# A change to a kernel

A Trainium2 kernel in Tile. Each change is traced through the code before it is run; then its result is given, and at the end why.

## The inputs

From the reference program:

~~~python
kernel_name = 'mk_conv_preact_d2_conv_nhwc256_1cafa3'
def setup_inputs(seed: int = 0):
    np.random.seed(seed)
    _w = jnp.asarray
    def _rec_inputs():
        import jax
        import jax.numpy as jnp
        _gk = jax.random.key(seed)
        x = -0.0003929 + 0.9999 * jax.random.normal(jax.random.fold_in(_gk, 1), (16, 64, 64, 256), jnp.float32)
        return x
    x = _rec_inputs()
    def _L0_conv_setup():
        import jax, jax.numpy as jnp
        import numpy as np
        HEADS = 8
        DIM_HEAD = 32
        SCALE = DIM_HEAD ** (-0.5)
        key = jax.random.key(seed)
        k1, k2, k3 = jax.random.split(key, 3)
        B, H, W, C = (16, 64, 64, 256)
        hidden = HEADS * DIM_HEAD
        x = jax.random.normal(k1, (B, H, W, C), dtype=jnp.float32)
        w_qkv = jax.random.normal(k2, (C, 3 * hidden), dtype=jnp.float32) * (1.0 / np.sqrt(C))
        w_out = jax.random.normal(k3, (hidden, C), dtype=jnp.float32) * (1.0 / np.sqrt(hidden))
        return {'x': x, 'w_qkv': w_qkv, 'w_out': w_out}
    _L0_conv_all = _L0_conv_setup()
    _L0_conv_in = {k: v for k, v in _L0_conv_all.items() if k in ('w_qkv', 'w_out', )}
    del _L0_conv_all
    def _L1_conv_setup():
        import jax, jax.numpy as jnp
        import numpy as np
        KSZ = 7
        HEADS, HS = (8, 32)
        F = HEADS * HS
        def _unfold(x, k):
            p = (k - 1) // 2
            B, H, W, C = x.shape
            xp = jnp.pad(x, ((0, 0), (p, p), (p, p), (0, 0)))
            pats = [xp[:, i:i + H, j:j + W, :] for i in range(k) for j in range(k)]
            return jnp.stack(pats, axis=-1)
        key = jax.random.key(seed)
        ks = jax.random.split(key, 8)
        B, H, W, C = (2, 64, 64, 256)
        s = 1.0 / np.sqrt(C).astype(np.float32)
        return {'x': jax.random.normal(ks[0], (B, H, W, C), jnp.float32), 'Wq': jax.random.normal(ks[1], (C, F), jnp.float32) * s, 'bq': jnp.zeros((F,), jnp.float32), 'Wk': jax.random.normal(ks[2], (C, F), jnp.float32) * s, 'bk': jnp.zeros((F,), jnp.float32), 'Wv': jax.random.normal(ks[3], (C, F), jnp.float32) * s, 'bv': jnp.zeros((F,), jnp.float32), 'emb0': jax.random.normal(ks[4], (F // 2, KSZ, 1), jnp.float32), 'emb1': jax.random.normal(ks[5], (F // 2, 1, KSZ), jnp.float32)}
    _L1_conv_all = _L1_conv_setup()
    _L1_conv_in = {k: v for k, v in _L1_conv_all.items() if k in ('Wq', 'bq', 'Wk', 'bk', 'Wv', 'bv', 'emb0', 'emb1', )}
    del _L1_conv_all
    return {
        "x": x,
        "L0_conv_w_qkv": _L0_conv_in["w_qkv"],
        "L0_conv_w_out": _L0_conv_in["w_out"],
        "L1_conv_Wq": _L1_conv_in["Wq"],
        "L1_conv_bq": _L1_conv_in["bq"],
        "L1_conv_Wk": _L1_conv_in["Wk"],
        "L1_conv_bk": _L1_conv_in["bk"],
        "L1_conv_Wv": _L1_conv_in["Wv"],
        "L1_conv_bv": _L1_conv_in["bv"],
        "L1_conv_emb0": _L1_conv_in["emb0"],
        "L1_conv_emb1": _L1_conv_in["emb1"],
    }
~~~

## The kernel

This version passes the check below. Parts that the changes do not touch are left out, as marked.

~~~python
from contextlib import ExitStack
import numpy as np
import concourse.bass as bass
import concourse.tile as tile
from concourse import mybir
from concourse._compat import with_exitstack
from concourse.masks import make_identity
F32 = mybir.dt.float32
BF16 = mybir.dt.bfloat16
I32 = mybir.dt.int32
AF = mybir.ActivationFunctionType
ALU = mybir.AluOpType
AX = mybir.AxisListType
PSUM = bass.MemoryType.PSUM
DRAM = bass.MemoryType.DRAM
P = 128
W = 64
C = 256
HEADS, HD = 8, 32
NS = 8
NT = W * W
KS, PAD = 7, 3
WP = 72
NB = WP // 8
WIN = 8 + 2 * PAD
NCH = WIN // 2 * WIN
RING = 16
SLOTS = 2 * RING + KS - 1
BIG = 1e30
SCALE = HD**-0.5
ORDERED = {mybir.EngineType.PE, mybir.EngineType.Activation, mybir.EngineType.DVE, mybir.EngineType.SP}
# ... lines 32 to 41 stand in the diff
C_COLS = 768
def shape_constants():
    p = np.arange(P)
    c = np.zeros((P, C_COLS), np.float32)
    c[:, C_GRP : C_GRP + P] = (p[:, None] // 8 == p[None, :] // 8) / 8.0
    slot = p % 64
    r = np.arange(RING)
    off = (slot[:, None] - r[None, :]) % RING
    for hg in range(2):
        dyn = (slot >= 32 + 16 * hg) & (slot < 48 + 16 * hg)
        sel = (off[:, :, None] == np.arange(KS)) & dyn[:, None, None]
        c[:, C_DSEL + 112 * hg : C_DSEL + 112 * (hg + 1)] = sel.reshape(P, -1)
        c[:, C_RING + 16 * hg : C_RING + 16 * (hg + 1)] = np.where(dyn[:, None] & (off >= KS), -BIG, 0)
        stat = (slot >= 32) & ~dyn
        far = (slot[:, None] - np.arange(W)[None, :]) % RING >= KS
        c[:, C_STAT + 64 * hg : C_STAT + 64 * (hg + 1)] = np.where(stat[:, None] & far, -BIG, 0)
    for pl in range(2):
        head = 2 * pl + p // 64
        c[:, C_HSEL + 128 * pl : C_HSEL + 128 * (pl + 1)] = p[:, None] // HD == head[None, :]
    rr, cc = np.divmod(np.arange(WP * WP), WP)
# ... lines 62 to 70 stand in the diff
        self.tc, self.nc, self.cp, self.io = tc, nc, cp, io
        cpk = io["cpk"]
        def tile_of(shape, name):
            return cp.tile(shape, F32, tag=name, name=name)
        self.ident = ident = tile_of([P, P], "ident")
        make_identity(nc, ident)
        self.grp = tile_of([P, P], "grp")
        nc.sync.dma_start(self.grp, cpk[:, C_GRP : C_GRP + P])
        self.wqkv_sb = tile_of([P, 2, 3 * C], "wqkv")
        self.wout_sb = tile_of([P, 2, C], "wout")
        for dst, src in ((self.wqkv_sb, "w_qkv"), (self.wout_sb, "w_out")):
            nc.sync.dma_start(dst, io[src].rearrange("(k p) f -> p k f", p=P))
        self.bk_sb = tile_of([P, 2], "bk")
        nc.sync.dma_start(self.bk_sb, io["bk"].rearrange("(k p) -> p k", p=P), allow_slow_non_contiguous=True)
        self.bv_sb = tile_of([P, C], "bv")
        nc.sync.dma_start(self.bv_sb, io["bv"].partition_broadcast(P))
        self.ctx_bd = [tile_of([P, P], f"ctxbd{i}") for i in range(2)]
        self.blockdiag = tile_of([P, P], "blockdiag")
        nc.gpsimd.memset(self.blockdiag, 0.0)
        for h in range(4):
# ... lines 91 to 111 stand in the diff
                    nc.vector.tensor_copy(emb_bd[rows, hg, :KS, h], emb_sb[rows, hg])
                emb = emb_bd[:, hg].rearrange("p a b -> p (a b)")
                pt = psum(f"wqT{hg}")
                for k in range(2):
                    nc.tensor.transpose(pt[:, k * P : (k + 1) * P], wq_sb[:, k, hg * P : (hg + 1) * P], self.ident)
                nc.vector.tensor_copy(wqT[:, hg], pt[:, :C])
                for k in range(2):
                    pe = psum(f"we{hg}{k}")
                    nc.tensor.matmul(pe[:, :32], wqT[:, hg, k * P : (k + 1) * P], emb, start=True, stop=True)
                    nc.vector.tensor_copy(self.wpos[:, k, 32 * hg : 32 * hg + 32], pe[:, :32])
                pb = psum(f"be{hg}")
                nc.tensor.matmul(pb[:32, :1], emb, self.biases[:, 2 + hg : 3 + hg], start=True, stop=True)
                for a in range(2):
                    p0 = 64 * a + 32 * hg
                    nc.vector.tensor_copy(self.biases[p0 : p0 + 32, 4:5], pb[:32, :1])
    def residues(self, psum):
        tc, nc, cp, io, ident = self.tc, self.nc, self.cp, self.io, self.ident
        cpk = io["cpk"]
        def tile_of(shape, name):
            return cp.tile(shape, F32, tag=name, name=name)
        self.wk_sb = tile_of([P, 2, C], "wk")
        self.wv_sb = tile_of([P, 2, C], "wv")
        for dst, src in ((self.wk_sb, "wk"), (self.wv_sb, "wv")):
# ... lines 135 to 141 left out
        with tc.tile_pool(name="setup", bufs=1) as sp:
            wq_sb = sp.tile([P, 2, C], F32, tag="wq", name="wq_sb")
# ... lines 144 to 150 left out
            emb_sb = sp.tile([P, 2, KS], F32, tag="emb", name="emb_sb")
            nc.sync.dma_start(emb_sb[:, 0], io["emb0"].rearrange("p a b -> p (a b)"))
            nc.sync.dma_start(emb_sb[:, 1], io["emb1"].rearrange("p a b -> p (a b)"))
            emb_bd = sp.tile([P, 2, 4, KS], F32, tag="embbd", name="emb_bd")
# ... lines 155 to 157 left out
            wqT = sp.tile([P, 2, C], F32, tag="wqT", name="wqT")
# ... lines 159 to 194 left out
                    be = sp.tile([P, KS], F32, tag="be", name=f"be{hg}{pl}_sb")
# ... lines 196 to 215 left out
        for _ in self.group_steps(stats, eps, small, psum, name, result):
# ... lines 217 to 229 left out
        mean = small.tile([P, 2], F32, tag="gnm", name=f"gnm{name}")
# ... lines 231 to 240 left out
        rstd = small.tile([P, 2], F32, tag="gnr", name=f"gnr{name}")
# ... lines 242 to 256 left out
        for hg in range(2):
# ... lines 258 to 265 left out
        for hg in range(2):
# ... lines 267 to 275 left out
        for hg in range(2):
            nc.vector.tensor_tensor(self.ctx_bd[hg], pxs[hg][:, :P], self.blockdiag, ALU.mult)
        for hg in range(2):
# ... lines 279 to 296 left out
    def values(self, s, xn, pv, v4):
        nc = self.nc
        pv = pv.rearrange("p a (t c) -> p (a t) c", c=C)
        for t in range(4):
            n0 = s * 512 + t * P
            for k in range(2):
                nc.tensor.matmul(pv[:, t], xn[:, k, n0 : n0 + P], self.wv_sb[:, k], start=(k == 0), stop=(k == 1))
        v4 = v4.rearrange("p (t c) -> p t c", c=C)
        nc.vector.tensor_tensor(v4, pv, self.bv_sb.unsqueeze(1).to_broadcast([P, 4, C]), ALU.add)
        return v4
def attention_fast(tc, io, ok):
    nc = tc.nc
    with ExitStack() as ctx:
        cp = ctx.enter_context(tc.tile_pool(name="cp", bufs=1))
        ps = ctx.enter_context(tc.tile_pool(name="ps", bufs=1, space=PSUM))
        double = [ps.tile([P, 2, 512], F32, tag=f"pd{i}", name=f"pd{i}") for i in range(2)]
        single = [ps.tile([P, 512], F32, tag=f"ps{i}", name=f"ps{i}") for i in range(4)]
        turn = [0, 0]
        def psum2():
            turn[0] += 1
            return double[turn[0] % 2]
# ... lines 318 to 358 stand in the diff
        wk = w2
        bias = cp.tile([P, 5], F32, tag="bias", name="bias")
        bv = cp.tile([P, C], F32, tag="bvn", name="bvn")
        ones = cp.tile([P, HD], F32, tag="ones", name="ones")
        nc.gpsimd.memset(ones, 1.0)
        zb = cp.tile([P, P], BF16, tag="zb", name="zb")
        nc.gpsimd.memset(zb, 0.0)
        tops = cp.tile([P, 32], F32, tag="tops", name="tops")
        others = cp.tile([P, 32], F32, tag="others", name="others")
        nc.gpsimd.memset(tops, 0.0)
        nc.gpsimd.memset(others, 0.0)
        work = ctx.enter_context(tc.tile_pool(name="work", bufs=4))
        tail = ctx.enter_context(tc.tile_pool(name="tail", bufs=1))
        sums = ctx.enter_context(tc.tile_pool(name="sums", bufs=3))
        vwin = ctx.enter_context(tc.tile_pool(name="vwin", bufs=2))
        small = ctx.enter_context(tc.tile_pool(name="small", bufs=2))
        def work_tile(name):
            return work.tile([P, 1024], F32, tag="work", name=name)
        def window(name):
            return vwin.tile([P, 2 * NB * P], F32, tag="vw", name=name)
        def watch(total, x, w):
            nc.gpsimd.tensor_tensor(total[:, :w], total[:, :w], x, ALU.add)
        def strip(s):
            return slice(s * 512, (s + 1) * 512)
        def halves(b):
            return [img[0][0], img[1][b % 2]], [img[0][1], img[1][1 - b % 2]]
        def load_half(b, k):
            x = halves(b)[0][k]
            for s in ORDER:
                nc.sync.dma_start(x[:, strip(s)], xc[b, :, k, strip(s)])
        def load_tokens(b, q):
            t = window(f"xtok{b}_{q}")[:, : 8 * (C + 1)].rearrange("p (t c) -> p t c", c=C + 1)
# ... lines 391 to 393 left out
        def strip_stats(st, x, k, s):
            nc.vector.bn_stats(st[:, k, s], x[k][:, strip(s)])
        def stats_tile(name):
            return small.tile([P, 2, NS, 6], F32, tag="st", bufs=1, name=name)
        def normalise(xn, x, mean, rstd, s):
# ... lines 399 to 415 stand in the diff
            def first(p):
                return ORDER[p // 2] * 512 + (p % 2) * 2 * P
            def queries_keys(p):
                ps = psum2()
                for t in range(2):
                    n0 = first(p) + t * P
                    for k in range(2):
                        nc.tensor.matmul(
                            ps[:, t], xn[k][:, n0 : n0 + P], n.wqkv_sb[:, k, : 2 * C], start=(k == 0), stop=(k == 1)
                        )
                e = work_tile(f"eq{b}_{p}").rearrange("p (t c) -> p t c", t=2)
# ... lines 427 to 446 left out
            def transposed(p):
# ... lines 448 to 453 left out
                dst = qq[:, :, first(p) : first(p) + 2 * P]
                src = pt.rearrange("p (g c) -> p g c", g=2)
                if p % 2:
                    nc.scalar.copy(dst, src)
                else:
                    nc.vector.tensor_copy(dst, src)
            for p in range(16 + 1):
                if p < 16:
                    if p % 2 == 0 and p // 2 + 1 < NS and p // 2 + 1 >= ready:
                        normalise(xn, x, mean, rstd, ORDER[p // 2 + 1])
                    eq[p] = queries_keys(p)
                if p == 1:
                    mu = n.spread(mean, lambda name: other[1], small, f"{b}")
                if 1 <= p <= 16:
                    context(p - 1)
                    if p % 4 == 0 and p // 4 + 1 < 4:
                        xtok[p // 4 + 1] = load_tokens(b, p // 4 + 1)
                if p >= 2:
                    transposed(p - 2)
            r = small.tile([P, 2, 1], F32, tag="krz", name=f"krz{b}")
            z = small.tile([P, 2, 1], F32, tag="kz", name=f"kz{b}")
            cc = work_tile(f"cc{b}")[:, : 2 * C].rearrange("p (a c) -> p a c", c=C)
            for hg in range(2):
                nc.vector.reciprocal(r[:, hg], pc[hg][:, C : C + 1])
                nc.vector.scalar_tensor_tensor(cc[:, hg], pc[hg][:, :C], r[:, hg], mu, ALU.mult, ALU.subtract)
            transposed(15)
            cT = work_tile(f"cT{b}")[:, :512].rearrange("p (a c) -> p a c", c=P)
            n.output_weights(cc, rstd, bank, cT, w2, f"{b}")
            for hg in range(2):
                nc.vector.tensor_copy(z[:, hg], pc[hg][:, C : C + 1])
            watch(tops, r.rearrange("p a b -> p (a b)"), 2)
# ... lines 485 to 505 stand in the diff
        def scale(to, w, rstd):
            for k in range(2):
                nc.vector.tensor_scalar(to[:, k], w[:, k], rstd[:, k : k + 1], None, ALU.mult)
        def fold_bias(mean, weights, columns, psum):
            for i in columns:
                for a in range(2):
                    half = slice(64 * a, 64 * a + 64)
                    for k in range(2):
                        w = weights[:, k] if i == 4 else weights[:, k, P * (i % 2) + 64 * a : P * (i % 2) + 64 * a + 64]
                        nc.tensor.matmul(psum[half, i : i + 1], w, mean[:, k : k + 1], start=(k == 0), stop=(k == 1))
            span = slice(columns[0], columns[-1] + 1)
            nc.vector.tensor_tensor(bias[:, span], n.biases[:, span], psum[:, span], ALU.subtract)
        def evacuate(i, dst, src, bias):
            if i:
                nc.scalar.activation(dst, src, AF.Identity, bias=bias)
            else:
                nc.vector.tensor_scalar(dst, src, bias, None, ALU.add)
        def placed(a, hg):
            return a.rearrange("p (r w) -> p r w", w=W) if hg == 0 else a.rearrange("p (w r) -> p r w", r=W)
        def positional_products(i, x, pair):
            for k in range(2):
                for a in range(2):
                    nc.tensor.matmul(
                        single[i][64 * a : 64 * a + 64],
                        wpos[:, k],
                        x[k][:, strip(pair[a])],
                        start=(k == 0),
                        stop=(k == 1),
                    )
        def positional(i, pair):
            for a in range(2):
                for hg in range(2):
                    rows = slice(64 * a + 32 * hg, 64 * a + 32 * hg + 32)
# ... lines 539 to 553 stand in the diff
                p0 = 64 * (h % 2) + 32
                row = pos[hg][0, RING, h]
                src = bass.AP(row.tensor, row.offset, [[4 * W, RING], [SLOTS * 4 * W, W], [1, W]])
                nc.sync.dma_start(qq[p0 + RING * hg : p0 + RING * hg + RING, h // 2], src)
                nc.sync.dma_start(qq[p0 + RING * (1 - hg) : p0 + RING * (1 - hg) + RING, h // 2], io["ring"])
        def values(b, s, x):
            pv, _ = banks()
            v4 = work_tile(f"v4_{b}_{s}").rearrange("p (t c) -> p t c", c=C)
            for i in range(2):
                pi = pv[i].rearrange("p (t c) -> p t c", c=C)
                for t in range(2):
                    n0 = s * 512 + (2 * i + t) * P
                    for k in range(2):
                        nc.tensor.matmul(pi[:, t], x[k][:, n0 : n0 + P], wv[:, k], start=(k == 0), stop=(k == 1))
            for i in range(2):
# ... lines 569 to 588 stand in the diff
                    for a in range(2):
                        for k in range(2):
                            nc.tensor.matmul(
                                ps[a],
                                wgt[:, k, hg * P : (hg + 1) * P],
                                x[k][:, strip(pair[a])],
                                start=(k == 0),
                                stop=(k == 1),
                            )
                    for a in range(2):
                        for h in range(4):
                            rows = slice(h * HD, (h + 1) * HD)
                            d0 = 64 * (h % 2)
                            for u, p0, m, w, view in pieces(pair[a]):
                                src = view(ps[a][rows])
                                if what:
# ... lines 605 to 621 stand in the diff
            def by_row(a):
                return a.rearrange("p (r w) -> p r w", w=16) if hg == 0 else a.rearrange("p (w r) -> p r w", r=16)
            def moved(a):
                return a if hg == 0 else a.rearrange("p r w -> p w r")
            def rows_of(a, r0, r1):
                if hg == 0:
                    return a.rearrange("p (h n) -> p h n", h=4)[:, :, 16 * r0 : 16 * r1]
                return a.rearrange("p (x r) -> p x r", r=16)[:, :, r0:r1]
            def scores(t, c):
                ps = psum2()
                lo, hi = span(c)
                r0, r1 = lo - 8 * c + 2 * PAD, hi - 8 * c + 2 * PAD
                for pl in range(2):
                    for e, u, w0, w1 in ((0, 2 * t, 0, 10), (1, 2 * t + 1, 0, 16), (0, 2 * t + 2, 10, 16)):
                        for ab in range(2):
                            rows = slice(64 * ab, 64 * ab + 64)
# ... lines 638 to 669 left out
            def weighted(t, c, e, z, vw):
# ... lines 671 to 692 left out
                for i in range(2):
                    a, m = max(lo, 32 * i), min(hi, 32 * i + 32)
                    for h in range(4 if a < m else 0):
# ... lines 696 to 698 left out
                        else:
                            src = z[:, x0, 16 * (a - lo) : 16 * (m - lo)]
# ... lines 701 to 707 left out
            def finish(t):
# ... lines 709 to 718 left out
                watch(others, rc[:, 0], 32)
                watch(tops, rc[:, 1], 32)
                rz = r.rearrange("p (r j w) -> p j r w", j=2, w=8)
                pv = pv.rearrange("p j (r w) -> p j r w", w=8) if hg == 0 else pv.rearrange("p j (w r) -> p j r w", w=8)
                for j in range(2):
                    nc.vector.tensor_tensor(pv[:, j], pv[:, j], rz[:, j], ALU.mult)
                    add = pv[:, j]
                    w0 = 16 * t + 8 * j
                    for s in (2 * t + j, (2 * t + j + 1) % NS):
                        for _, p0, m, w, view in pieces(s):
# ... lines 729 to 735 stand in the diff
                new = None
                if step < len(groups):
                    i, g = groups[step]
                    new = (i, g, [])
                    for c in range(2 * g, min(2 * g + 2, NB)):
# ... lines 741 to 746 stand in the diff
                    i, g, es = held
                    for c, e, z in es:
                        weighted(UNITS[i], c, e, z, vw[i])
                    if g == 4:
                        vw.pop(i)
                        if i + 2 < 4:
                            vw[i + 2] = load_window(b, hg, UNITS[i + 2])
# ... lines 754 to 783 stand in the diff
                pairs = [ORDER[i : i + 2] for i in range(0, NS, 2)]
                positional_products(0, x, pairs[0])
                pb = bank("fold")
                fold_bias(mean, wpos, (4,), pb)
                scale(wv, wv, rstd)
# ... lines 789 to 792 left out
                pv = bank("foldv")
# ... lines 794 to 799 left out
                for i, s in enumerate(KEYED):
                    values(b, s, x)
                    if i == 1:
                        scale(wk, wk, rstd)
                        scale(wq, wq, rstd)
                    if i == 3:
                        load_rings(0)
                pb = bank("fold2")
                fold_bias(mean, wk, (0, 1), pb)
# ... lines 809 to 818 stand in the diff
                    for s in ((3,), (4, 5), (6, 7), (1, 2, 0))[i]:
                        nc.sync.dma_start(out[b, :, hg, strip(s)], y[hg][:, strip(s)])
                def between0(i, g):
                    if more and i == 0 and g == 0:
                        load_weights(wv, "wv")
                    if g == 4:
# ... lines 825 to 838 stand in the diff
                    if g == 4:
                        if more and i >= 2:
                            xtok[i - 2] = load_tokens(b + 1, i - 2)
# ... lines 842 to 847 stand in the diff
                    if i == 2 and g == 0:
                        steps = n.group_steps(st, 1e-5, small, next_bank, f"0_{b + 1}", gn)
                    if i == 2 and g < 3:
# ... lines 851 to 857 stand in the diff
                nc.vector.tensor_reduce(m[:, i : i + 1], total, AX.X, ALU.add)
            nc.vector.tensor_reduce(m[:, 3:4], m[:, :3], AX.X, ALU.add)
            pm = bank("range_t")
            nc.tensor.transpose(pm[:1, :P], m[:, 3:4], n.ident)
            worst = small.tile([1, 1], F32, tag="worst", name="worst")
            nc.vector.tensor_reduce(worst, pm[:1, :P], AX.X, ALU.add)
            nc.vector.tensor_scalar(ok, worst, 1e30, None, ALU.is_le)
def attention_general(tc, io):
    nc = tc.nc
    with ExitStack() as ctx:
        cp = ctx.enter_context(tc.tile_pool(name="gcp", bufs=1))
# ... lines 869 to 879 left out
        kaug = [cp.tile([P, WP, WP], F32, tag=f"kaug{i}", name=f"kaug{i}") for i in range(2)]
# ... lines 881 to 884 left out
        xc, xt, out, v = io["xc"], io["xt"], io["out"], io["vimg"]
        with tc.tile_pool(name="gzeros", bufs=1) as zp:
            zero = zp.tile([WP, WP * C // 4], F32, tag="zero", name="gzero")
# ... lines 888 to 890 left out
        B = xc.shape[0]
        x = cp.tile([P, 2, NT], F32, tag="gx", name="gx")
        xn = cp.tile([P, 2, NT], F32, tag="gxn", name="gxn")
        qk = cp.tile([P, 2, NT], F32, tag="gqk", name="gqk")
        w2 = cp.tile([P, 2, C], F32, tag="gw2", name="gw2")
        work = ctx.enter_context(tc.tile_pool(name="gwork", bufs=4))
        win = ctx.enter_context(tc.tile_pool(name="gwin", bufs=1))
        tok = ctx.enter_context(tc.tile_pool(name="gtok", bufs=1))
        small = ctx.enter_context(tc.tile_pool(name="gsmall", bufs=2))
        def work_tile(name):
            return work.tile([P, 1024], F32, tag="work", name=name)
        def strip(s):
            return slice(s * 512, (s + 1) * 512)
        def group_norm(eps, name):
            st = small.tile([P, 2, NS, 6], F32, tag="st", name=f"gst{name}")
# ... lines 906 to 908 left out
            mean, rstd = n.group_stats(st, eps, small, psum_o, f"g{name}")
# ... lines 910 to 913 left out
        def regroup(back):
            for k in range(2):
                t = xn[:, k]
                flat, strips = (x[:, k], t) if back else (t, x[:, k])
                flat = flat.rearrange("p (r m d) -> p r m d", m=RING, d=4)
                for u in range(NB):
                    if 0 < u < NB - 1:
                        part = strips[:, strip(u)].rearrange("p (r w) -> p r w", w=8)
                        w0 = 8 * u - PAD
                        spans = [(w0, 8)] if u % 2 else [(w0, PAD), (w0 + PAD, 8 - PAD)]
                        for w, m in spans:
                            a = flat[:, :, w % RING : w % RING + m, w // RING]
# ... lines 926 to 935 stand in the diff
            for s in range(NS):
                nc.sync.dma_start(x[:, :, strip(s)], src[:, :, strip(s)])
            mean, rstd = group_norm(1e-5, "0")
            mu = n.spread(mean, psum_o, small, "g")
            rz = []
            for hg in range(2):
                kt = qk[:, hg]
                km = small.tile([P, NS], F32, tag="km", name=f"gkm{hg}")
                for s in range(NS):
                    pk = psum1(f"gpk{hg}_{s}")
# ... lines 946 to 958 left out
                for q in range(4):
                    sl = kt[:, q * 1024 : (q + 1) * 1024]
# ... lines 961 to 968 left out
                xtok = tok.tile([P, 4, C], F32, tag="xtok", name=f"gxtok{s}")
# ... lines 970 to 1040 left out
        def local_attention(hg):
# ... lines 1042 to 1090 left out
            for s in range(NS):
                vw = win.tile([NCH, 2, 8, P], F32, tag="vw", name=f"gvw{hg}_{s}")
# ... lines 1093 to 1098 left out
                for t in range(4):
# ... lines 1100 to 1131 left out
                    for c in range(2):
                        pt = psum1(f"gpt{hg}_{s}_{t}_{c}")
                        for h in range(4):
                            n0 = h * 2 * NCH + c * NCH
# ... lines 1136 to 1147 left out
                xv = x[:, hg, strip(s)].rearrange("p (r m8 w d) -> p m8 d r w", m8=2, w=8, d=4)
                ov = o.rearrange("p (d m8 r w) -> p m8 d r w", m8=2, r=8, w=8)
                for m8 in range(2):
                    nc.vector.tensor_tensor(xv[:, m8], ov[:, m8], xv[:, m8], ALU.add)
        for b in range(B):
            image(xc[b], xt[b], out[b])
@with_exitstack
# ... lines 1155 to 1161 stand in the diff
    ok = flags.tile([1, 1], I32, tag="ok", name="ok")
    attention_fast(tc, io, ok)
    rv = nc.values_load(ok[0:1, 0:1], min_val=0, max_val=1)
    with tc.If(rv < 1):
        attention_general(tc, io)
_WEIGHTS = {
    "w_qkv": "L0_conv_w_qkv",
    "w_out": "L0_conv_w_out",
    "wq": "L1_conv_Wq",
# ... lines 1171 to 1178 left out
def kernel(**inputs):
# ... lines 1180 to 1182 left out
    x = np.asarray(inputs["x"])
    B = x.shape[0]
    order = block_order()
    rows = x.reshape(B, NT, C)[:, order]
    tiles = rows.reshape(B, NS, 4, P, C)[:, list(ORDER)].reshape(B, NS // 2, 8, P, C)
    arrays = {
        "xc": np.ascontiguousarray(rows.transpose(0, 2, 1).reshape(B, 2, P, NT).transpose(0, 2, 1, 3)),
        "xt": np.ascontiguousarray(tiles.transpose(0, 1, 3, 2, 4)),
# ... lines 1191 to 1197 stand in the diff
    }
    io["out"] = nc.dram_tensor("out_0", (B, P, 2, NT), F32, kind="ExternalOutput").ap()
    with tile.TileContext(nc) as tc:
        attention_kernel(tc, io)
    r = run_bass_kernel_spmd(nc, [{f"in_{n}": a for n, a in arrays.items()}], core_ids=[0])
    y = np.empty((B, NT, C), np.float32)
    y[:, order] = np.asarray(r.results[0]["out_0"]).transpose(0, 3, 2, 1).reshape(B, NT, C)
    return y.reshape(B, W, W, C)
~~~

## The check

Each version is built for the chip and then run in the instruction-level simulator with its race detector on. The run must end, and the outputs must be finite and agree with the reference within bounds. A version can fail by a data race, a semaphore race, a deadlock, NaN or inf, wrong values, a read of memory that it has not written, or a refusal by the build. The simulator fills memory that was never written with NaN and refuses most reads of bytes that still belong to an earlier tile. Tile gives a tile its slot at its first write; tiles of one tag take their slots in the order in which the code first writes them, while other ready work may be reordered; a deadlock over slots is found when the kernel is built.

## Change 1, to the kernel above

~~~diff
--- before.py
+++ after.py
@@ -32,10 +32,10 @@
 UNITS = (1, 2, 3, 0)
 KEYED = (2, 3, 4, 5, 6, 7, 1, 0)
 ORDER = (3, 4, 5, 6, 7, 1, 2, 0)
-EDGE = (5, 3)
+EDGE = 3
 def block_order():
     pos = np.arange(NT).reshape(W, W)
-    edge = [pos[16 * g : 16 * g + 16, a:e].ravel() for g in range(4) for a, e in ((0, EDGE[0]), (W - EDGE[1], W))]
+    edge = [np.concatenate([pos[:, W - EDGE :], pos[:, : 8 - EDGE]], 1).ravel()]
     inner = [pos[:, 8 * u - PAD : 8 * u - PAD + 8].ravel() for u in range(1, NB - 1)]
     return np.concatenate(edge + inner)
 C_GRP, C_DSEL, C_RING, C_STAT, C_HSEL = 0, 128, 352, 384, 512
@@ -62,9 +62,11 @@
     o = np.arange(RING)[:, None]
     onehot = np.concatenate([rr[None] % RING == o, cc[None] % RING == o]).astype(np.float32)
     blocks = onehot.reshape(2 * RING, WP, NB, 8).transpose(0, 2, 1, 3).reshape(2 * RING, -1)
+    left = p % 8 >= EDGE
+    edge = np.stack([left, ~left], 1).astype(np.float32)
     far = np.where((np.arange(RING)[:, None] - np.arange(W)[None]) % RING >= KS, -BIG, 0.0)
     ring = np.broadcast_to(far[:, None, :], (RING, W, W)).reshape(RING, NT)
-    return c, onehot, np.ascontiguousarray(blocks), ring.astype(np.float32)
+    return c, onehot, np.ascontiguousarray(blocks), ring.astype(np.float32), edge
 class Net:
     def __init__(self, tc, cp, io):
         nc = tc.nc
@@ -91,21 +93,22 @@
             nc.gpsimd.memset(self.blockdiag[HD * h : HD * (h + 1), HD * h : HD * (h + 1)], 1.0)
         self.neghalf = tile_of([P, 1], "neghalf")
         nc.gpsimd.memset(self.neghalf, -0.5)
-    def positions(self, psum):
+    def positions(self, psum, work_tile):
         tc, nc, cp, io = self.tc, self.nc, self.cp, self.io
         self.wpos = cp.tile([P, 2, 2 * 32], F32, tag="wpos", name="wpos")
         self.biases = cp.tile([P, 5], F32, tag="biases", name="biases")
         nc.sync.dma_start(self.biases[:, 0:2], io["bk"].rearrange("(k p) -> p k", p=P), allow_slow_non_contiguous=True)
         nc.sync.dma_start(self.biases[:, 2:4], io["bq"].rearrange("(k p) -> p k", p=P), allow_slow_non_contiguous=True)
-        with tc.tile_pool(name="setup", bufs=1) as sp:
-            wq_sb = sp.tile([P, 2, C], F32, tag="wq", name="wq_sb")
-            nc.sync.dma_start(wq_sb, io["wq"].rearrange("(k p) f -> p k f", p=P))
-            emb_sb = sp.tile([P, 2, KS], F32, tag="emb", name="emb_sb")
-            nc.sync.dma_start(emb_sb[:, 0], io["emb0"].rearrange("p a b -> p (a b)"))
-            nc.sync.dma_start(emb_sb[:, 1], io["emb1"].rearrange("p a b -> p (a b)"))
-            emb_bd = sp.tile([P, 2, 8, 4], F32, tag="embbd", name="emb_bd")
-            nc.gpsimd.memset(emb_bd, 0.0)
-            wqT = sp.tile([P, 2, C], F32, tag="wqT", name="wqT")
+        both = work_tile("wq_both").rearrange("p (a k c) -> p a k c", a=2, k=2)
+        wq_sb, wqT = both[:, 0], both[:, 1]
+        nc.sync.dma_start(wq_sb, io["wq"].rearrange("(k p) f -> p k f", p=P))
+        emb = work_tile("emb_both")
+        emb_sb = emb[:, : 2 * KS].rearrange("p (g o) -> p g o", g=2)
+        nc.sync.dma_start(emb_sb[:, 0], io["emb0"].rearrange("p a b -> p (a b)"))
+        nc.sync.dma_start(emb_sb[:, 1], io["emb1"].rearrange("p a b -> p (a b)"))
+        emb_bd = emb[:, 64:128].rearrange("p (g o h) -> p g o h", g=2, o=8)
+        nc.gpsimd.memset(emb_bd, 0.0)
+        if True:
             for hg in range(2):
                 for h in range(4):
                     rows = slice(32 * h, 32 * h + 32)
@@ -318,41 +321,29 @@
         def banks():
             i = turn[1] % 4
             turn[1] += 1
-            if i % 2:
-                return single[i - 1 : i + 1], (0, 1)
-            return [double[i // 2][:, j] for j in range(2)], (i // 2, i // 2)
+            if i >= 2:
+                return single[2 * i - 4 : 2 * i - 2], (0, 1)
+            return [double[i][:, j] for j in range(2)], (i, i)
         def bank(name):
             return psum2()[:, 0]
         def next_bank(name):
             return double[(turn[0] + 1) % 2][:, 0]
-        n = Net(tc, cp, io)
-        n.positions(bank)
         xc, xt, out, vpad, pos = io["xc"], io["xt"], io["out"], io["vpad"], io["pos"]
         B = xc.shape[0]
-        with tc.tile_pool(name="zeros", bufs=1) as zp:
-            zero = zp.tile([P, 8 * C], F32, tag="zero", name="zero")
-            nc.gpsimd.memset(zero, 0.0)
-            last = WP - PAD - W
-            for v in vpad:
-                rows = v.rearrange("a r w c -> a r (w c)")
-                for r0, m in ((0, PAD), (WP - last, last)):
-                    for a in range(NB):
-                        nc.sync.dma_start(rows[a, r0 : r0 + m], zero[:m])
-                nc.sync.dma_start(v[0, PAD : PAD + W, :PAD].rearrange("r w c -> r (w c)"), zero[:W, : PAD * C])
-                nc.sync.dma_start(v[NB - 1, PAD : PAD + W, PAD:].rearrange("r w c -> r (w c)"), zero[:W, : last * C])
-            far = zp.tile([W, 8 * C], F32, tag="far", name="far")
-            nc.gpsimd.memset(far, -BIG)
-            for d in pos:
-                for i in range(2):
-                    part = d[:, RING + 8 * i : RING + 8 * i + 8].rearrange("a s h w -> a (s h w)")
-                    nc.sync.dma_start(part, far)
         img = [[cp.tile([P, NT], F32, tag=f"img{k}{i}", name=f"img{k}{i}") for i in range(2)] for k in range(2)]
+        for j in range(4):
+            for k in range(2):
+                for t in ORDER[2 * j : 2 * j + 2]:
+                    sl = slice(t * 512, (t + 1) * 512)
+                    nc.sync.dma_start(img[k][0][:, sl], xc[0, :, k, sl])
+        n = Net(tc, cp, io)
         qq = cp.tile([P, 2, NT], F32, tag="qq", name="qq")
         kaug = [cp.tile([P, NB, WP, 8], F32, tag=f"kaug{i}", name=f"kaug{i}") for i in range(2)]
         for k in kaug:
             for ab in range(2):
                 nc.gpsimd.memset(k[64 * ab : 64 * ab + 32], 0.0)
-                nc.sync.dma_start(k[64 * ab + 32 : 64 * ab + 64].rearrange("p a b c -> p (a b c)"), io["blocks"])
+        edge = cp.tile([P, 2], F32, tag="edge", name="edge")
+        nc.sync.dma_start(edge, io["edge"])
         w2 = cp.tile([P, 2, C], F32, tag="w2", name="w2")
         wpos = cp.tile([P, 2, 64], F32, tag="wposn", name="wposn")
         wq, wv = (cp.tile([P, 2, C], F32, tag=f"w{i}n", name=f"w{i}n") for i in "qv")
@@ -399,17 +390,23 @@
             for k in range(2):
                 n.normalise(xn[k][:, strip(s)], x[k][:, strip(s)], mean, rstd, k)
         def pieces(s):
-            if s:
-                yield s, 0, 8, 8 * s - PAD, lambda a: a.rearrange("p (r w) -> p r w", w=8)
-                return
-            for u, p0, m, n0, w in ((0, PAD, EDGE[0], 0, 0), (NB - 1, 0, EDGE[1], 16 * EDGE[0], W - EDGE[1])):
-                def view(a, m=m, n0=n0):
-                    part = a.rearrange("p (g n) -> p g n", g=4)[:, :, n0 : n0 + 16 * m]
-                    return part.rearrange("p g (r w) -> p g r w", w=m)
-                yield u, p0, m, w, view
-        def by_rows(a, like):
-            return a.rearrange("p (g r) w -> p g r w", g=4) if len(like.shape) == 4 else a
-        def layer0(b, x, xn, mean, rstd, xtok, ready):
+            cut = [(s, 0, 8, 8 * s - PAD)] if s else [(NB - 1, 0, EDGE, W - EDGE), (0, EDGE, 8 - EDGE, 0)]
+            for u, p0, m, w in cut:
+                yield u, p0, m, w, lambda a, p0=p0, m=m: a.rearrange("p (r w) -> p r w", w=8)[:, :, p0 : p0 + m]
+        def fill():
+            for d in pos:
+                part = d[:, RING : 2 * RING].rearrange("a s h w -> a (s h w)")
+                nc.sync.dma_start(part, qq[:W, 0])
+            for k in kaug:
+                for ab in range(2):
+                    nc.sync.dma_start(k[64 * ab + 32 : 64 * ab + 64].rearrange("p a b c -> p (a b c)"), io["blocks"])
+            zero = kaug[0][:32].rearrange("p a b c -> p (a b c)")
+            for v in vpad:
+                flat = v.rearrange("u h n c d -> (u h n) (c d)").rearrange("(a x) y -> a x y", a=8)
+                for a in range(8):
+                    row = flat[a]
+                    nc.sync.dma_start(bass.AP(row.tensor, row.offset, [[NB * WP * 8, 32], [1, NB * WP * 8]]), zero)
+        def layer0(b, x, xn, mean, rstd, xtok, ready, midway=None):
             mu = None
             pc, other = single[:2], single[2:]
             eq = {}
@@ -485,21 +482,22 @@
             watch(others, z.rearrange("p a b -> p (a b)"), 2)
             st = stats_tile(f"st1_{b}")
             for s in ORDER:
+                if s == ORDER[2] and midway:
+                    midway()
                 py, _ = banks()
-                for hg in range(2):
-                    for co in range(2):
-                        nc.tensor.matmul(
-                            py[co],
-                            w2[:, hg, co * P : (co + 1) * P],
-                            qq[:, hg, strip(s)],
-                            start=(hg == 0),
-                            stop=(hg == 1),
-                        )
+                for i in range(4):
+                    hg, co = divmod(i, 2) if s == ORDER[0] else (i % 2, i // 2)
+                    nc.tensor.matmul(
+                        py[co],
+                        w2[:, hg, co * P : (co + 1) * P],
+                        qq[:, hg, strip(s)],
+                        start=(hg == 0),
+                        stop=(hg == 1),
+                    )
                 for co in range(2):
                     xv = x[co][:, strip(s)]
                     nc.vector.tensor_tensor(xv, py[co], xv, ALU.add)
-                for k in range(2):
-                    strip_stats(st, x, k, s)
+                    strip_stats(st, x, co, s)
             return st
         def load_weights(to, name):
             nc.sync.dma_start(to, io[name].rearrange("(k p) f -> p k f", p=P))
@@ -539,15 +537,15 @@
                     image = placed(qq[32 * hg : 32 * hg + 32, 0], hg)
                     for _, _, m, w, view in pieces(pair[a]):
                         src = view(single[i][rows])
-                        evacuate(i % 2, by_rows(image[:, :, w : w + m], src), src, bias[rows, 4:5])
+                        evacuate(i % 2, image[:, :, w : w + m], src, bias[rows, 4:5])
         def store_rings():
             line = SLOTS * 4 * W
             for hg in range(2):
                 for a in range(4):
-                    for o in (0, RING):
-                        row = pos[hg][RING * a, o]
-                        dst = bass.AP(row.tensor, row.offset, [[W, 4 * KS], [line + 4 * W, RING], [1, W]])
-                        src = qq[32 * hg : 32 * hg + 4 * KS, 0, 1024 * a : 1024 * (a + 1)]
+                    for o, r in ((RING, 0), (0, RING - KS + 1)):
+                        row = pos[hg][RING * a + r, o + r]
+                        dst = bass.AP(row.tensor, row.offset, [[W, 4 * KS], [line + 4 * W, RING - r], [1, W]])
+                        src = qq[32 * hg : 32 * hg + 4 * KS, 0, W * (RING * a + r) : W * RING * (a + 1)]
                         nc.sync.dma_start(dst, src)
         def load_rings(hg):
             for h in range(4):
@@ -569,20 +567,25 @@
                 pi = pv[i].rearrange("p (t c) -> p t c", c=C)
                 nc.vector.tensor_tensor(v4[:, 2 * i : 2 * i + 2], pi, bv.unsqueeze(1).to_broadcast([P, 2, C]), ALU.add)
             v = vpad[b % 2]
-            line = 8 * C
-            if s:
-                row = v[s, PAD, 0]
-                nc.sync.dma_start(bass.AP(row.tensor, row.offset, [[C, P], [RING * line, 4], [1, C]]), v4)
-                return
-            for u, w, m, p0 in ((0, PAD, EDGE[0], 0), (NB - 1, 0, EDGE[1], 16 * EDGE[0])):
-                for t in range(4):
-                    row = v[u, PAD + 16 * t, w]
-                    nc.sync.dma_start(
-                        bass.AP(row.tensor, row.offset, [[line, 16], [C, m], [1, C]]), v4[p0 : p0 + 16 * m, t]
-                    )
+            cuts = ((0, 64 - 8 * PAD, 8 * PAD, 0), (64 - 8 * PAD, P - 8 * PAD, 0, 1), (P - 8 * PAD, P, 0, 2))
+            parts = [(s, v4)]
+            if s == 0:
+                parts = []
+                for i, u in enumerate((0, NB - 1)):
+                    one = work_tile(f"v4_{b}_{s}_{u}").rearrange("p (t c) -> p t c", c=C)
+                    nc.vector.tensor_scalar(one, v4, edge[:, i : i + 1], None, ALU.mult)
+                    parts.append((u, one))
+            for u, vt in parts:
+                for hg, queue in enumerate((nc.sync, nc.scalar)):
+                    for p0, p1, n0, c in cuts:
+                        row = v[u, hg, n0, c]
+                        place = bass.AP(row.tensor, row.offset, [[NB * P, p1 - p0], [2 * P, 4], [1, P]])
+                        queue.dma_start(place, vt[p0:p1, :, hg * P : (hg + 1) * P])
         def keys_queries(b, hg, x):
             for what in range(2):
                 for i in range(0, NS, 2):
+                    if what and i == NS - 2:
+                        yield
                     ps, engines = banks()
                     pair = KEYED[i : i + 2]
                     wgt = wq if what else wk
@@ -605,17 +608,17 @@
                                     dst = placed(qq[d0 : d0 + HD, h // 2], hg)[:, :, w : w + m]
                                 else:
                                     dst = kaug[h // 2][d0 : d0 + HD, u, PAD : PAD + W, p0 : p0 + m]
-                                evacuate(engines[a], by_rows(dst, src), src, bias[rows, 2 * what + hg : 2 * what + hg + 1])
+                                if what and hg:
+                                    dst, src = dst.rearrange("p r w -> p w r"), src.rearrange("p r w -> p w r")
+                                evacuate(engines[a], dst, src, bias[rows, 2 * what + hg : 2 * what + hg + 1])
         def load_window(b, hg, t):
             vw = window(f"vw{b}_{hg}_{t}").rearrange("p (j c d) -> p j c d", j=2, d=P)
             v = vpad[b % 2]
             for j in range(2):
                 for e, u in enumerate((2 * t + 2 * j, 2 * t + 1)):
-                    row = v[u, 0, 0, hg * P : (hg + 1) * P]
-                    src = bass.AP(row.tensor, row.offset, [[C, 64], [64 * C, NB], [1, P]])
-                    nc.sync.dma_start(vw[64 * e : 64 * e + 64, j], src)
+                    nc.sync.dma_start(vw[64 * e : 64 * e + 64, j], v[u, hg])
             return vw
-        def local_attention(b, hg, x, y, vw, after_scores, between):
+        def local_attention(b, hg, x, y, vw, queries, after_scores, between):
             outs, zs = single[:2], single[2:]
             def span(c):
                 return max(8 * c - 2 * PAD, 0), min(8 * c + 8, W)
@@ -729,7 +732,7 @@
                             a, e = max(w, w0), min(w + m, w0 + 8)
                             if a < e:
                                 xv, yv = (view(i[hg][:, strip(s)])[..., a - w : e - w] for i in (x, y))
-                                nc.gpsimd.tensor_tensor(yv, xv, by_rows(add[:, :, a - w0 : e - w0], xv), ALU.add)
+                                nc.gpsimd.tensor_tensor(yv, xv, add[:, :, a - w0 : e - w0], ALU.add)
             groups = [(i, g) for i in range(4) for g in range(5)]
             held = None
             for step in range(len(groups) + 1):
@@ -741,6 +744,8 @@
                         e = scores(UNITS[i], c)
                         new[2].append((c, e, both_chunks(UNITS[i], c, e, before) if c else None))
                         before = e
+                    if step == 0:
+                        next(queries, None)
                     if step == len(groups) - 1:
                         after_scores()
                 if held:
@@ -754,30 +759,32 @@
                         finish(UNITS[i])
                     between(i, g)
                 held = new
-        load_weights(wv, "wv")
-        wm = small.tile([P, 2], F32, tag="wm", name="wm")
-        nc.vector.tensor_reduce(wm[:, 0:1], wv.rearrange("p a b -> p (a b)"), AX.X, ALU.max, apply_absolute_value=True)
-        nc.vector.tensor_reduce(wm[:, 1:2], n.bv_sb, AX.X, ALU.max, apply_absolute_value=True)
-        nc.vector.tensor_scalar(wm, wm, 1e27, None, ALU.mult)
-        watch(others, wm, 2)
+        nc.gpsimd.memset(qq[:W, 0], -BIG)
         with tc.manual_schedule(engines=ORDERED):
             x, xn = halves(0)
             st = stats_tile("st0_0")
-            for k in range(2):
-                load_half(0, k)
-            for k in range(2):
-                for s in ORDER:
-                    strip_stats(st, x, k, s)
+            for j in range(4):
+                for k in range(2):
+                    for s in ORDER[2 * j : 2 * j + 2]:
+                        strip_stats(st, x, k, s)
             gn = n.group_stats(st, 1e-5, small, bank, "0_0")
             xtok = {q: load_tokens(0, q) for q in range(2)}
             for s in ORDER[:2]:
                 normalise(xn, x, *gn, s)
             load_weights(wv, "wv")
             load_weights(wq, "wq")
+            fill()
+            def midway():
+                n.positions(bank, work_tile)
+                wm = small.tile([P, 2], F32, tag="wm", name="wm")
+                nc.vector.tensor_reduce(wm[:, 0:1], wv.rearrange("p a b -> p (a b)"), AX.X, ALU.max, apply_absolute_value=True)
+                nc.vector.tensor_reduce(wm[:, 1:2], n.bv_sb, AX.X, ALU.max, apply_absolute_value=True)
+                nc.vector.tensor_scalar(wm, wm, 1e27, None, ALU.mult)
+                watch(others, wm, 2)
             for b in range(B):
                 more = b + 1 < B
                 x, xn = halves(b)
-                st = layer0(b, x, xn, *gn, xtok, 2)
+                st = layer0(b, x, xn, *gn, xtok, 2, None if b else midway)
                 load_weights(wk, "wk")
                 mean, rstd = n.group_stats(st, 1e-5, small, bank, f"1_{b}")
                 scale(wpos, n.wpos, rstd)
@@ -809,10 +816,10 @@
                 fold_bias(mean, wq, (2, 3), pb)
                 vw = {i: load_window(b, 0, UNITS[i]) for i in range(2)}
                 if more:
-                    load_half(b + 1, 1)
                     st = stats_tile(f"st0_{b + 1}")
                     x_next, xn_next = halves(b + 1)
-                keys_queries(b, 0, x)
+                queries = keys_queries(b, 0, x)
+                next(queries)
                 y = [xn[0], x[1]]
                 vw1 = {}
                 def store_out(hg, i):
@@ -825,14 +832,15 @@
                         if i >= 2:
                             vw1[i - 2] = load_window(b, 1, UNITS[i - 2])
                         store_out(0, i)
-                    if more and i and g < 3 and 3 * (i - 1) + g < NS:
-                        strip_stats(st, x_next, 1, ORDER[3 * (i - 1) + g])
-                local_attention(b, 0, x, y, vw, lambda: load_rings(1), between0)
-                keys_queries(b, 1, x)
-                if more:
-                    load_weights(wq, "wq")
-                if more:
-                    load_half(b + 1, 0)
+                    if more and g < 4:
+                        s = ORDER[4 * (i % 2) + g]
+                        if i < 2:
+                            nc.sync.dma_start(x_next[1][:, strip(s)], xc[b + 1, :, 1, strip(s)])
+                        else:
+                            strip_stats(st, x_next, 1, s)
+                local_attention(b, 0, x, y, vw, queries, lambda: load_rings(1), between0)
+                queries = keys_queries(b, 1, x)
+                next(queries)
                 steps, gn, xtok = None, [], {}
                 def between1(i, g):
                     nonlocal steps
@@ -842,6 +850,9 @@
                         store_out(1, i)
                     if not more:
                         return
+                    if i == 0 and g == 0:
+                        load_weights(wq, "wq")
+                        load_half(b + 1, 0)
                     if i == 1 and g < 4:
                         for s in ORDER[2 * g : 2 * g + 2]:
                             strip_stats(st, x_next, 0, s)
@@ -851,7 +862,7 @@
                         next(steps, None)
                     if i == 3 and g in (1, 2):
                         normalise(xn_next, x_next, *gn, ORDER[g - 1])
-                local_attention(b, 1, x, y, vw1, lambda: None, between1)
+                local_attention(b, 1, x, y, vw1, queries, lambda: None, between1)
             m = small.tile([P, 4], F32, tag="range", name="range")
             nc.gpsimd.memset(m, 0.0)
             for i, total in enumerate((tops, others)):
@@ -926,10 +937,9 @@
                             c = part[:, :, w - w0 : w - w0 + m]
                             nc.vector.tensor_copy(c if back else a, a if back else c)
                     else:
-                        m, n0, w = (EDGE[0], 0, 0) if u == 0 else (EDGE[1], 16 * EDGE[0], W - EDGE[1])
-                        part = strips[:, strip(0)].rearrange("p (g n) -> p g n", g=4)[:, :, n0 : n0 + 16 * m]
-                        c = part.rearrange("p g (r w) -> p g r w", w=m)
-                        a = flat.rearrange("p (g r) m d -> p g r m d", g=4)[:, :, :, w % RING : w % RING + m, w // RING]
+                        j0, m, w = (EDGE, 8 - EDGE, 0) if u == 0 else (0, EDGE, W - EDGE)
+                        c = strips[:, strip(0)].rearrange("p (r w) -> p r w", w=8)[:, :, j0 : j0 + m]
+                        a = flat[:, :, w % RING : w % RING + m, w // RING]
                         nc.vector.tensor_copy(c if back else a, a if back else c)
                 nc.vector.tensor_copy(x[:, k], t)
         def image(src, tokens, dst):
@@ -1155,7 +1165,7 @@
 def attention_kernel(ctx: ExitStack, tc: tile.TileContext, io):
     nc = tc.nc
     dram = ctx.enter_context(tc.tile_pool(name="dram", bufs=1, space=DRAM))
-    io["vpad"] = [dram.tile([NB, WP, 8, C], F32, tag=f"vpad{i}", name=f"vpad{i}") for i in range(2)]
+    io["vpad"] = [dram.tile([NB, 2, 64, NB, P], F32, tag=f"vpad{i}", name=f"vpad{i}") for i in range(2)]
     io["pos"] = [dram.tile([W, SLOTS, 4, W], F32, tag=f"pos{i}", name=f"pos{i}") for i in range(2)]
     io["vimg"] = dram.tile([WP, WP, C], F32, tag="vimg", name="vimg")
     flags = ctx.enter_context(tc.tile_pool(name="flags", bufs=1))
@@ -1191,7 +1201,7 @@
     }
     for name, given in _WEIGHTS.items():
         arrays[name] = np.ascontiguousarray(inputs[given])
-    arrays["cpk"], arrays["onehot"], arrays["blocks"], arrays["ring"] = shape_constants()
+    arrays["cpk"], arrays["onehot"], arrays["blocks"], arrays["ring"], arrays["edge"] = shape_constants()
     io = {
         n: nc.dram_tensor(f"in_{n}", a.shape, mybir.dt.from_np(a.dtype), kind="ExternalInput").ap()
         for n, a in arrays.items()
~~~

### Trace

1. Hunks in order.
 - `EDGE = 3` and `block_order`: strip 0 becomes 64 rows by 8 columns.
 - `shape_constants`: new array `edge`, 128 by 2.
 - `positions`: pool "setup" is replaced by two "work" tiles.
 - `banks`: new order of the double and single PSUM tiles. The zeros pool goes, and image loads come first. `kaug` loses its `blocks` load here, and tile `edge` is added.
 - `pieces` is rewritten and `by_rows` dropped. `fill` is new, and `layer0` gets `midway`.
 - Output loop of `layer0`: matmul order and stats.
 - `store_rings`: second write cut to rows 10..15.
 - `values`: new `vpad` layout, masked copies, and the ACT queue.
 - `keys_queries` becomes a generator, with transposed evacuation views.
 - `load_window` reads `v[u, hg]`; `local_attention` resumes the generator at step 0.
 - Main loop: loads of the next image and of `wq` move.
 - `regroup`, the `vpad` shape and the arrays follow.

2. Token order. A strip 0 token is 8·row + j, where j 0..2 are columns 61..63 and j 3..7 are columns 0..4. Inner u=1 covers 5..12 and u=7 covers 53..60, so all 64 columns appear once. `pieces(0)` yields (8, p0=0, m=3, w=61) and (0, p0=3, m=5, w=0). In `kaug`, block 0 columns 3..7 are image 0..4, and block 8 columns 0..2 are padded 64..66, image 61..63. The lambda binds `p0` and `m` as defaults, so a late call sees its own piece. `regroup` uses the same pairs: w=61 gives m 13..15 with d=3, which matches `(r m d)`.

3. Value layout. Is each token put where `load_window` reads it? A block has 72·8 = 576 = 9·64 entries, flat = 64c + n. Tile t, partition p has flat (16t+3)·8 + p = 128t + 24 + p. The cuts are p 0..39 with n=24+p, c=2t; p 40..103 with n=p−40, c=2t+1; p 104..127 with n=p−104, c=2t+2. At t=3 the last c is 8, the last index of NB=9. Strides `[NB * P, ...], [2 * P, 4], [1, P]` match `[NB, 2, 64, NB, P]`. The source `vt[p0:p1, :, ...]` takes partitions from dim 0 only, as the Trainium skill on SBUF requires.

4. Strip 0 masks: `left = p % 8 >= EDGE` selects columns 3..7 for u=0, and the complement selects 0..2 for u=8. Because p runs over 128 and 128 is a multiple of 8, p%8 equals j for every t. The unselected columns receive zeros, which is what the padding must hold. `edge` is loaded before use, and the operands are SBUF fp32 with a [P,1] scalar. Three work tiles fit four slots, and their DMAs depend only on earlier work.

5. Are padding bytes of `vpad` written? `fill` views 1152 rows of 1152 as 8 by 144; 144·1152 = 165888 = 32·5184. The source `kaug[0][:32]` is the memset region, 9·72·8 = 5184 wide. Keys overwrite it only later in program order, so Tile holds that write behind these reads. Both buffers are covered entirely.

6. `pos`: `fill` sets slots 16..31 from `qq[:W, 0]`, 64 by 4096, memset to −BIG ahead; 16·4·64 = 4096. `load_rings` starts at slot `RING` and takes 16. The write at offset 16 puts row r in slots 16+r..22+r, at most 37 of 38. The offset 0 write reaches slot 16 only if r+6 ≥ 16, so r ≥ 10: `RING - KS + 1` = 10. Its source is columns 64·(16a+10) to 1024(a+1), six rows. Slots below 16 are never read, so leaving them unwritten harms nothing. `layer0` rewrites `qq` after the fill, a tracked write after read.

7. `positions` inside `midway`. `wq_both` is 2·2·256 = 1024 columns; `emb_both` uses columns 0..13 and 64..127. The loop rebinds `emb`, but `emb_sb` and `emb_bd` were taken before. Columns 14..63 are never read, and column o=7 is zeroed. `n.wpos` and `n.biases` are first read in `scale(wpos, n.wpos, rstd)` and `fold_bias`, after `layer0`. Does the range check read a scaled `wv`? `load_weights(wv, "wv")` precedes, and `scale(wv, wv, rstd)` follows `layer0`, so it sees raw weights.

8. PSUM: i=0,1 give double[0], double[1]; i=2,3 give single[0:2], single[2:4]. `midway` runs between iterations, after `xv = py + xv` has drained the prior pair, so its `psum2` banks hold nothing live. Each `py[co]` is one 2 KiB bank, so two open groups do not share `has_written` bits; both matmul orders begin with hg=0 and `start`. `pc` is read by the `z` copies before the loop.

9. Generator: does step 0 need the queries held back? The held pair is `KEYED[6:8]` = (1, 0), columns 0..12 and 61..63. Step 0 scores unit 1, columns 16..31, fed by strips 2, 3, 4. All keys precede the yield, so blocks 2, 3, 4 of `kaug` are ready. `next(queries, None)` runs before units 2, 3, 0. Per image there are 8+8+8+8 bank calls, so the held call gets single[2:4]; `held` is None there, so no printed `weighted` call has used `zs` yet. The inner lines of `both_chunks` are left out; it is called with no output bank. Transposing both `dst` and `src` keeps elements paired.

10. Moved loads. `load_half(b + 1, 0)` overwrites img[0][0], which the held queries of hg=1 read. `between1(0, 0)` is called at step 1, with `held` from step 0, after the generator finished; the same holds for `load_weights(wq, "wq")`. `x_next[1]` is the old `xn[1]`, free by then: i=0,1 load ORDER 0..7, and i=2,3 take stats of those same eight, before `steps` starts in `between1`. Wk shares `w2` but all keys are done by then.

11. New ACT DMAs wait on DVE writes of `v4`, which wait on PE; all are earlier in program order, so no cycle forms among ordered engines. Tile supplies the semaphores, and the DRAM reads by `load_window` are ordered behind both queues' writes through that tracking. SBUF gains `edge`, 8 bytes of data per partition.

12. Weighing: nothing followed through to a failure. The riskiest access is the query pair delayed past the first scores; `UNITS = (1, 2, 3, 0)` with `KEYED` ending in 1, 0 closes it. The remaining risk lies in left-out lines and in build checks. The forecast is a pass.

Verdict before the run: it passes the check (chance of passing: 83 in 100).

### Result

The version passed the check.

## Why change 1 passed

A near version deadlocked:

~~~text
DeadlockException: Deadlock detected!
Tile xtok0_3_469 (needed by I-470, InstMemset from kernel.py::382) is waiting for a slot of tag 'vw' of pool 'vwin' (bufs=2); all of that tag's slots are held by xtok0_1_201, xtok0_2_331.
Tile emb_both_428 (needed by I-431, InstMemset from kernel.py::110) is waiting for a slot of tag 'work' of pool 'work' (bufs=4); all of that tag's slots are held by eq0_6_367, eq0_7_389, eq0_8_413, wq_both_426.
If the tiles on a line above must be live at the same time, raise bufs= for their tag or give some of them another tag.
  line 1210, in kernel: with tile.TileContext(nc) as tc:
~~~

From that version to this one:

~~~diff
--- before.py
+++ after.py
@@ -460,6 +460,4 @@
                         normalise(xn, x, mean, rstd, ORDER[p // 2 + 1])
                     eq[p] = queries_keys(p)
-                if p == 8 and midway:
-                    midway()
                 if p == 1:
                     mu = n.spread(mean, lambda name: other[1], small, f"{b}")
@@ -485,4 +483,6 @@
             st = stats_tile(f"st1_{b}")
             for s in ORDER:
+                if s == ORDER[2] and midway:
+                    midway()
                 py, _ = banks()
                 for i in range(4):
~~~

The place most able to break is the two "work" tiles that `positions` takes when called from `midway`. That tag has four slots, from `tc.tile_pool(name="work", bufs=4)`.

In the near version `midway()` ran inside the p loop at p == 8, after `eq[p] = queries_keys(p)` but before `context(p - 1)` and `transposed(p - 2)` of that trip. The message shows the result: eq0_6, eq0_7, eq0_8 and wq_both hold all four slots, and emb_both finds none. The oldest tile likely gives its slot back only after `transposed(6)`. Under `tc.manual_schedule(engines=ORDERED)` that work stands behind the PE and DVE instructions of `positions`, which need emb_both, so the wait closes on itself. The xtok0_3 line is likely a consequence: xtok0_1 cannot be freed before `context(7)`, also after `midway()`.

Here the call sits at `if s == ORDER[2] and midway:` in the output loop. `transposed(15)` and `n.output_weights(cc, rstd, bank, cT, w2, f"{b}")` precede it, so every eq tile, cc and cT has its last printed use earlier in program order, and both tiles can take slots. The deciding rule is the message's: a tile needs a free slot of its tag.

On a chip. No chip run of this version is shown, and a pass in the simulator leaves that open.

The trace in hindsight. The forecast was right. Step 12 decided it, on no fault having been followed through, and named the delayed query pair as riskiest. The real risk, slots of tag "work" at `midway`, was never counted: step 7 checked columns and the order of weights, step 8 the PSUM banks, step 4 only the three tiles of `values`, and step 11 only the new DMAs. Step 7 is wrong that `n.biases` is first read after `layer0`: the matmul in `positions` itself reads `self.biases[:, 2 + hg : 3 + hg]`, after the loads issued there. Step 9 left the inner lines of `both_chunks` unseen. The pass settles the held queries and the `vpad` padding in the simulator only.

To carry over. When a setup routine that takes tiles from a shared tag is called from inside a software-pipelined loop on ordered engines, count the tiles of that tag whose last use is still ahead at the exact call point, plus its own, against `bufs`.
